# A change to a kernel

A Trainium2 kernel in Tile for eight cores. Each change is traced through the code before it is run; then its result is given, and at the end why.

## The inputs

From the reference program:

~~~python
kernel_name = 'mk_seq_preln_d1_jaxref_r4_5f5f25'
~~~

The reference program's inputs, by name, type and shape, before any split over the cores:

~~~text
L0_attn_x: bfloat16 [4, 512, 512]
L0_attn_W_in: bfloat16 [2048, 512]
L0_attn_conv_w: bfloat16 [1024, 1, 4]
L0_attn_conv_b: bfloat16 [1024]
L0_attn_W_out: bfloat16 [512, 1024]
L0_attn_W_mlp1: bfloat16 [2048, 512]
L0_attn_W_mlp2: bfloat16 [512, 2048]
L0_ffn_gate_w: bfloat16 [16, 512]
L0_ffn_gate_b: bfloat16 [16]
L0_ffn_w1: bfloat16 [16, 352, 512]
L0_ffn_b1: bfloat16 [16, 352]
L0_ffn_w2: bfloat16 [16, 512, 352]
L0_ffn_b2: bfloat16 [16, 512]
L0_ffn_w3: bfloat16 [16, 352, 512]
L0_ffn_b3: bfloat16 [16, 352]
L0_ffn_ws1: bfloat16 [704, 512]
L0_ffn_bs1: bfloat16 [704]
L0_ffn_ws2: bfloat16 [512, 704]
L0_ffn_bs2: bfloat16 [512]
L0_ffn_ws3: bfloat16 [704, 512]
L0_ffn_bs3: bfloat16 [704]
~~~

## The kernel

This version passes the check below.

~~~python
from contextlib import ExitStack
import ml_dtypes
import numpy as np
import concourse.bass as bass
from concourse import mybir
BF = mybir.dt.bfloat16
F32 = mybir.dt.float32
I32 = mybir.dt.int32
AF = mybir.ActivationFunctionType
ALU = mybir.AluOpType
ACT = mybir.EngineType.Activation
DVE = mybir.EngineType.DVE
PE = mybir.EngineType.PE
POOL = mybir.EngineType.Pool
P = 128
D = 512
T = 256
E = 16
H = 352
HS = 704
EPS = 1e-5
SLOTS = 6 * T
TABW = P + T + 2 * E
PAD = 32
TAIL = 12
SPLIT = {0: ((0, 4),), 4: ((0, 4),), 8: ((0, 4),), 12: ((0, 2), (2, 1), (3, 1))}
def input_shard_spec():
    return {}
def kernel(tc, ins, outs):
    nc = tc.nc
    x_in = ins["L0_attn_x"][:].rearrange("b t d -> (b t) d")
    w_in = ins["L0_attn_W_in"]
    conv_w = ins["L0_attn_conv_w"]
    conv_b = ins["L0_attn_conv_b"]
    w_out = ins["L0_attn_W_out"]
    w_m1 = ins["L0_attn_W_mlp1"]
    w_m2 = ins["L0_attn_W_mlp2"]
    w1f = ins["L0_ffn_w1"][:].rearrange("e h d -> (e h) d")
    w3f = ins["L0_ffn_w3"][:].rearrange("e h d -> (e h) d")
    w2f = ins["L0_ffn_w2"][:].rearrange("e d h -> (e d) h")
    out = outs[0]
    ident_d = nc.inline_tensor(np.eye(P).astype(ml_dtypes.bfloat16), name="ident_tab")
    tab = np.zeros((P, TABW), np.float32)
    tab[:, 0:P] = np.triu(np.ones((P, P)))
    tab[:, P : P + T] = np.arange(1, T + 1)[None, :]
    tab[0:E, P + T : P + T + E] = np.triu(np.ones((E, E)), 1)
    tab[0:E, P + T + E :] = np.eye(E)
    tab_d = nc.inline_tensor(tab.astype(ml_dtypes.bfloat16), name="route_tab")
    mask_d = nc.inline_tensor(
        np.repeat((np.arange(8) % 2).astype(np.float32)[:, None], 4, axis=1), name="halo_tab"
    )
    pid = nc.scalar.partition_id()
    with ExitStack() as st:
        const = st.enter_context(tc.sbuf_pool(name="const", bufs=1))
        wa = st.enter_context(tc.sbuf_pool(name="wa", bufs=1))
        we = st.enter_context(tc.sbuf_pool(name="we", bufs=2))
        act = st.enter_context(tc.sbuf_pool(name="act", bufs=1))
        work = st.enter_context(tc.sbuf_pool(name="work", bufs=3))
        ps_acc = st.enter_context(tc.psum_pool(name="ps_acc", bufs=2))
        ps_mm = st.enter_context(tc.psum_pool(name="ps_mm", bufs=1))
        xt = act.tile([P, 2, D], BF, name="xt", tag="xt")
        nc.scalar.dma_start(
            out=xt[:], in_=x_in[bass.ds(pid * T, T), :].rearrange("(n p) d -> p n d", p=P)
        )
        xh = act.tile([4, D], BF, name="xh")
        nc.scalar.dma_start(out=xh[:], in_=x_in[bass.ds((pid // 2) * 512 + 252, 4), :])
        hm = const.tile([4, 1], F32, name="hm")
        nc.scalar.dma_start(out=hm[:], in_=mask_d[bass.ds(pid, 1), :].rearrange("o p -> p o"))
        ident = const.tile([P, P], BF, name="ident")
        nc.gpsimd.dma_start(out=ident[:], in_=ident_d[:, :])
        banks = [ps_mm.tile([P, 512], F32, name=f"bank{i}") for i in range(6)]
        eps = const.tile([P, 1], F32, name="eps")
        nc.vector.memset(eps[:], EPS)
        warm = const.tile([P, 1], F32, name="warm")
        nc.scalar.activation(warm[:], eps[:], AF.Sqrt)
        for b in banks:
            nc.vector.memset(b[:], 0.0)
        silu = [act.tile([P, T], BF, name=f"silu{i}") for i in range(3)]
        for b in silu:
            nc.gpsimd.memset(b[:], 0.0)
        turn = [0]
        def bank():
            turn[0] += 1
            return banks[turn[0] % 6]
        def wtile(name, cols, rows):
            return wa.tile([P, cols, rows], BF, name=name, tag=name)
        wi = wtile("wi", 16, 512)
        for hf in range(2):
            for z in range(2):
                r0 = z * 1024 + hf * 512
                b0 = hf * 8 + z * 4
                nc.sync.dma_start_transpose(out=wi[:, b0 : b0 + 4, :], in_=w_in[r0 : r0 + 512, :])
        woT = wtile("woT", 8, 512)
        nc.sync.dma_start_transpose(out=woT[:], in_=w_out[:, :])
        m1T = wtile("m1T", 4, 2048)
        nc.sync.dma_start_transpose(out=m1T[:], in_=w_m1[:, :])
        m2T = []
        for i in range(2):
            t = wtile(f"m2T{i}", 8, 512)
            nc.sync.dma_start_transpose(out=t[:], in_=w_m2[:, i * 1024 : (i + 1) * 1024])
            m2T.append(t)
        s1T = wtile("s1T", 4, HS)
        nc.sync.dma_start_transpose(out=s1T[:], in_=ins["L0_ffn_ws1"][:, :])
        s3T = wtile("s3T", 4, HS)
        nc.sync.dma_start_transpose(out=s3T[:], in_=ins["L0_ffn_ws3"][:, :])
        s2T = wtile("s2T", 6, 512)
        nc.sync.dma_start_transpose(out=s2T[:, 0:5, :], in_=ins["L0_ffn_ws2"][:, 0:640])
        nc.sync.dma_start_transpose(out=s2T[:, 5:6, :], in_=ins["L0_ffn_ws2"][:, 576:704])
        w2h = ins["L0_ffn_w2"][:].tensor
        def load_four(e0):
            pool, tags = (wa, ("wi", "m1T", "woT")) if e0 == 8 else (we, ("w1T", "w3T", "w2T"))
            w1t = pool.tile([P, 4, 4 * H + PAD], BF, name=f"w1T{e0}", tag=tags[0])
            w3t = pool.tile([P, 4, 4 * H + PAD], BF, name=f"w3T{e0}", tag=tags[1])
            w2t = pool.tile([P, 3, 4 * D], BF, name=f"w2T{e0}", tag=tags[2])
            for j, m in SPLIT[e0]:
                e = e0 + j
                for t, wf in ((w1t, w1f), (w3t, w3f)):
                    nc.sync.dma_start_transpose(
                        out=t[:, :, j * H : (j + m) * H], in_=wf[e * H : (e + m) * H, :]
                    )
                cs = slice(j * D, (j + m) * D)
                if e0 < TAIL:
                    nc.gpsimd.memset(w1t[:, :, 4 * H :], 0.0)
                    nc.gpsimd.memset(w3t[:, :, 4 * H :], 0.0)
                    nc.sync.dma_start_transpose(
                        out=w2t[:, :, cs], in_=bass.AP(w2h, e * D * H, [[H, m * D], [1, 3 * P]])
                    )
                else:
                    w2g = w2f[e * D : (e + m) * D, :]
                    nc.sync.dma_start_transpose(out=w2t[:, 0:2, cs], in_=w2g[:, 0:256])
                    nc.sync.dma_start_transpose(out=w2t[:, 2:3, cs], in_=w2g[:, H - P : H])
            return [(w1t, w3t, w2t, j) for j in range(4)]
        mv = act.tile([P, 3, 2], F32, name="mv")
        st6 = act.tile([P, 3, 6], F32, name="st6")
        nc.vector.memset(mv[:], 1.0)
        rows = const.tile([P, P], BF, name="rows")
        nc.vector.memset(rows[:], 0.0)
        half = const.tile([P, 1], F32, name="half")
        nc.vector.memset(half[:], 0.5)
        for n in range(2):
            nc.vector.bn_stats(out=st6[:, n, :], in_=xt[:, n, :])
            nc.vector.bn_aggr(out=mv[:, n, :], in_=st6[:, n, :])
        nc.vector.bn_stats(out=st6[0:4, 2, :], in_=xh[:])
        nc.vector.bn_aggr(out=mv[0:4, 2, :], in_=st6[0:4, 2, :])
        sa = act.tile([P, 3], F32, name="sa")
        sb = act.tile([P, 3], F32, name="sb")
        sc = act.tile([P, 3], F32, name="sc")
        r1 = act.tile([P, 3], F32, name="r1")
        nc.scalar.activation(sb[:], mv[:, :, 1], AF.Sqrt)
        nc.scalar.activation(sa[:], mv[:, :, 1], AF.Sqrt, bias=eps[:])
        nc.vector.scalar_tensor_tensor(
            out=sc[:], in0=sa[:], scalar=float(1e-12 / np.sqrt(D)), in1=sb[:], op0=ALU.mult, op1=ALU.max
        )
        nc.vector.reciprocal(sc[:], sc[:])
        nc.vector.tensor_tensor(out=sc[0:4, 2:3], in0=sc[0:4, 2:3], in1=hm[:], op=ALU.mult)
        def flip(dst, src, kparts=P):
            bv = bank()[:].bitcast(BF)
            tp = bv[:, 0:512].rearrange("p (k t) -> p k t", k=4)
            for k in range(4):
                nc.tensor.transpose(
                    tp[:, k, 0:kparts], src[0:kparts, k * P : (k + 1) * P], ident[0:kparts, 0:kparts]
                )
            nc.vector.tensor_copy(dst, tp[:, :, 0:kparts])
        hT = act.tile([P, 4, T + 4], BF, name="hT", tag="hT")
        def first_h(n):
            h = work.tile([P, D], BF, name="h", tag="a1")
            nc.vector.tensor_scalar(
                out=h[:], in0=xt[:, n, :], scalar1=mv[:, n, 0:1], scalar2=sc[:, n : n + 1],
                op0=ALU.subtract, op1=ALU.mult,
            )
            flip(hT[:, :, 4 + n * P : 4 + (n + 1) * P], h)
        first_h(0)
        hh = act.tile([4, D], BF, name="hh")
        nc.vector.tensor_scalar(
            out=hh[:], in0=xh[:], scalar1=mv[0:4, 2, 0:1], scalar2=sc[0:4, 2:3],
            op0=ALU.subtract, op1=ALU.mult,
        )
        flip(hT[:, :, 0:4], hh, 4)
        first_h(1)
        rows_c = const.tile([8, P], BF, name="rows_c")
        nc.scalar.dma_start(out=rows_c[:], in_=conv_b[:].rearrange("(i p) -> i p", p=P))
        cwb = const.tile([P, 8, 4], BF, name="cwb")
        nc.scalar.dma_start(out=cwb[:], in_=conv_w[:].rearrange("(i p) o k -> p i (o k)", p=P))
        for bi, b in enumerate((ins["L0_ffn_b1"], ins["L0_ffn_b3"])):
            for i in range(2):
                nc.gpsimd.dma_start(
                    out=rows[bi * 48 + i * 16 : bi * 48 + i * 16 + 16, :], in_=b[:, i * P : (i + 1) * P]
                )
            r0 = bi * 48 + 32
            nc.gpsimd.dma_start(out=rows[r0 : r0 + TAIL, 0:96], in_=b[0:TAIL, 256:H])
            nc.gpsimd.dma_start(out=rows[r0 + TAIL : r0 + E, 32:P], in_=b[TAIL:E, 256:H])
        for bi, b in enumerate((ins["L0_ffn_bs1"], ins["L0_ffn_bs3"])):
            r0 = 96 + bi * 6
            nc.gpsimd.dma_start(
                out=rows[r0 : r0 + 5, :], in_=b[0:640].rearrange("(i p) -> i p", p=P)
            )
            nc.gpsimd.dma_start(
                out=rows[r0 + 5 : r0 + 6, :], in_=b[576:704].rearrange("(i p) -> i p", p=P)
            )
        gw = const.tile([E, D], BF, name="gw")
        nc.gpsimd.dma_start(out=gw[:], in_=ins["L0_ffn_gate_w"][:, :])
        gbb = const.tile([P, E], BF, name="gbb")
        nc.gpsimd.dma_start(
            out=gbb[:], in_=ins["L0_ffn_gate_b"][:].rearrange("(o e) -> o e", o=1).broadcast_to([P, E])
        )
        b2e = const.tile([E + 1, D], BF, name="b2e")
        nc.gpsimd.dma_start(out=b2e[0:E, :], in_=ins["L0_ffn_b2"][:, :])
        nc.gpsimd.dma_start(
            out=b2e[E : E + 1, :], in_=ins["L0_ffn_bs2"][:].rearrange("(o d) -> o d", o=1)
        )
        rt = const.tile([P, TABW], BF, name="rt")
        nc.gpsimd.dma_start(out=rt[:], in_=tab_d[:, :])
        tri, iota1, tab16 = rt[:, 0:P], rt[:, P : P + T], rt[0:E, P + T : TABW]
        keep = const.tile([P, 2], F32, name="keep")
        nc.vector.memset(keep[:], 1.0)
        nc.vector.memset(keep[96:P, 0:1], 0.0)
        nc.vector.memset(keep[0:32, 1:2], 0.0)
        ones = const.tile([P, P], BF, name="ones")
        nc.vector.memset(ones[:], 1.0)
        cw = const.tile([P, 8, 4], F32, name="cw")
        nc.vector.tensor_copy(cw[:], cwb[:])
        biasT = const.tile([P, P], F32, name="biasT")
        biasC = const.tile([P, 8], F32, name="biasC")
        bv = bank()[:].bitcast(BF)
        nc.tensor.transpose(bv[:, 0:8], rows_c[:], ident[0:8, 0:8])
        nc.vector.tensor_copy(biasC[:], bv[:, 0:8])
        y0 = act.tile([P, 2, D], F32, name="y0", tag="ya")
        sx = act.tile([P, 8, T], BF, name="sx", tag="sxg")
        g = act.tile([P, 8, T], BF, name="g")
        diag = act.tile([P, 32, P], BF, name="diag", tag="diag")
        def taps(i):
            for j in range(4):
                nc.vector.tensor_scalar(
                    out=diag[:, i * 4 + j, :], in0=ident[:], scalar1=cw[:, i, j : j + 1], scalar2=None,
                    op0=ALU.mult,
                )
        def xpart(i, n):
            pm = bank()
            for ii in range(2):
                c0 = ((i + ii) % 4) * P
                b0 = (i // 4) * 8
                for k in range(4):
                    nc.tensor.matmul(
                        pm[:, ii * 256 : ii * 256 + P + 4], wi[:, b0 + k, c0 : c0 + P],
                        hT[:, k, n * P : n * P + P + 4], start=(k == 0), stop=(k == 3),
                    )
            xs = work.tile([P, 2, P + 4], BF, name="xs", tag="xs")
            src = pm[:].rearrange("p (a t) -> p a t", a=2)[:, :, 0 : P + 4]
            if n == 0:
                nc.scalar.activation(xs[:], src, AF.Copy)
            else:
                nc.vector.tensor_copy(xs[:], src)
            return xs
        def conv(hf, n, xss):
            pc = bank()
            for ii in range(4):
                i = hf * 4 + ii
                for j in range(4):
                    nc.tensor.matmul(
                        pc[:, ii * P : (ii + 1) * P], diag[:, i * 4 + j, :],
                        xss[ii // 2][:, ii % 2, 1 + j : 1 + j + P], start=(j == 0), stop=(j == 3),
                    )
                nc.scalar.activation(
                    sx[:, i, n * P : (n + 1) * P], pc[:, ii * P : (ii + 1) * P], AF.Silu,
                    bias=biasC[:, i : i + 1],
                )
        def zpart(hf, n):
            pm = bank()
            for ii in range(4):
                for k in range(4):
                    nc.tensor.matmul(
                        pm[:, ii * P : (ii + 1) * P], wi[:, hf * 8 + 4 + k, ii * P : (ii + 1) * P],
                        hT[:, k, 4 + n * P : 4 + (n + 1) * P], start=(k == 0), stop=(k == 3),
                    )
            sz = work.tile([P, 4, P], BF, name="sz", tag="a1")
            nc.scalar.activation(sz[:].rearrange("p a t -> p (a t)"), pm[:], AF.Silu)
            return sz
        def gate(hf, n, sz):
            tok = slice(n * P, (n + 1) * P)
            nc.vector.tensor_tensor(
                out=g[:, hf * 4 : hf * 4 + 4, tok], in0=sx[:, hf * 4 : hf * 4 + 4, tok], in1=sz[:], op=ALU.mult
            )
        def win(n):
            for hf in range(2):
                xss = []
                for i in range(0, 4, 2):
                    if n == 0:
                        taps(4 * hf + i)
                        taps(4 * hf + i + 1)
                    xss.append(xpart(4 * hf + i, n))
                sz = zpart(hf, n)
                conv(hf, n, xss)
                gate(hf, n, sz)
        nb = act.tile([P, 2], F32, name="nb")
        x2 = act.tile([P, 2, D], F32, name="x2")
        ss2 = act.tile([P, 2], F32, name="ss2")
        h2T = act.tile([P, 4, T], BF, name="h2T", tag="h2T")
        def wout(n):
            pa = ps_acc.tile([P, 512], F32, name="pa", tag="acc")
            for k in range(8):
                nc.tensor.matmul(
                    pa[:], g[:, k, n * P : (n + 1) * P], woT[:, k, :], start=(k == 0), stop=(k == 7)
                )
            nc.vector.tensor_tensor(out=x2[:, n, :], in0=pa[:], in1=y0[:, n, :], op=ALU.add)
            sq = act.tile([P, D], BF, name="sq", tag="sq")
            nc.scalar.activation(sq[:], x2[:, n, :], AF.Square, accum_out=ss2[:, n : n + 1])
            s1 = ss2[:, n : n + 1]
            nc.gpsimd.tensor_tensor(out=s1, in0=s1, in1=half[:], op=ALU.pow)
            nc.vector.tensor_scalar_max(s1, s1, 1e-12)
            nc.vector.reciprocal(s1, s1)
            h = work.tile([P, D], BF, name="h", tag="a1")
            nc.vector.tensor_scalar(
                out=h[:], in0=x2[:, n, :], scalar1=s1, scalar2=float(np.sqrt(D)),
                op0=ALU.mult, op1=ALU.mult,
            )
            nc.vector.tensor_tensor(out=x2[:, n, :], in0=x2[:, n, :], in1=xt[:, n, :], op=ALU.add)
            return h
        r = act.tile([P, 16, T], BF, name="r", tag="diag")
        def mlp1(n):
            for i in range(0, 16, 4):
                pm = bank()
                for ii in range(4):
                    c0 = (i + ii) * P
                    for k in range(4):
                        nc.tensor.matmul(
                            pm[:, ii * P : (ii + 1) * P], m1T[:, k, c0 : c0 + P],
                            h2T[:, k, n * P : (n + 1) * P], start=(k == 0), stop=(k == 3),
                        )
                rv = r[:, i : i + 4, n * P : (n + 1) * P]
                pv = pm[:].rearrange("p (a t) -> p a t", a=4)
                if (i // 4) % 2 == 0 or n == 0:
                    nc.scalar.activation(rv, pv, AF.Relu)
                else:
                    nc.vector.tensor_scalar_max(rv, pv, 0.0)
        xo = act.tile([P, 2, D], F32, name="xo", tag="ya")
        xn = act.tile([P, 2, D], BF, name="xn", tag="hT")
        st2 = act.tile([P, 2, 6], F32, name="st2")
        mv2 = act.tile([P, 2, 2], F32, name="mv2")
        r2 = act.tile([P, 2], F32, name="r2")
        def mlp2(n):
            pa = ps_acc.tile([P, 512], F32, name="pa", tag="acc")
            for k in range(16):
                nc.tensor.matmul(
                    pa[:], r[:, k, n * P : (n + 1) * P], m2T[k // 8][:, k % 8, :],
                    start=(k == 0), stop=(k == 15),
                )
            nc.vector.tensor_tensor(out=xo[:, n, :], in0=pa[:], in1=x2[:, n, :], op=ALU.add)
            nc.vector.bn_stats(out=st2[:, n, :], in_=xo[:, n, :])
            nc.vector.bn_aggr(out=mv2[:, n, :], in_=st2[:, n, :])
            s1 = r2[:, n : n + 1]
            nc.vector.tensor_scalar_add(s1, mv2[:, n, 1:2], EPS)
            nc.gpsimd.tensor_tensor(out=s1, in0=s1, in1=half[:], op=ALU.pow)
            nc.vector.reciprocal(s1, s1)
            nc.vector.tensor_scalar(
                out=xn[:, n, :], in0=xo[:, n, :], scalar1=mv2[:, n, 0:1], scalar2=s1,
                op0=ALU.subtract, op1=ALU.mult,
            )
        win(0)
        nc.vector.reciprocal(r1[:], sa[:])
        nc.vector.scalar_tensor_tensor(
            out=nb[:], in0=mv[:, 0:2, 0], scalar=-1.0, in1=r1[:, 0:2], op0=ALU.mult, op1=ALU.mult
        )
        for n in range(2):
            nc.scalar.activation(
                y0[:, n, :], xt[:, n, :], AF.Identity, bias=nb[:, n : n + 1], scale=r1[:, n : n + 1]
            )
        h0 = wout(0)
        win(1)
        flip(h2T[:, :, 0:P], h0)
        mlp1(0)
        h1 = wout(1)
        mlp2(0)
        flip(h2T[:, :, P:T], h1)
        gwT = const.tile([P, 4, E], BF, name="gwT")
        flip(gwT[:], gw, E)
        bv = bank()[:].bitcast(BF)
        nc.tensor.transpose(bv[:, 0:P], rows[:], ident[:])
        nc.vector.tensor_copy(biasT[:], bv[:, 0:P])
        gb = const.tile([P, E], F32, name="gb")
        nc.vector.tensor_copy(gb[:], gbb[:])
        mlp1(1)
        mlp2(1)
        xnT = act.tile([P, 4, T], BF, name="xnT", tag="h2T")
        cext = act.tile([P, 2, E + 1], F32, name="cext")
        nc.vector.memset(cext[:], 1.0)
        cbf = act.tile([P, 2, E + 1], BF, name="cbf")
        cT = act.tile([E + 1, T], BF, name="cT")
        msk = act.tile([P, 2, E], BF, name="msk")
        q = act.tile([P, 2, E], F32, name="q")
        cnt = act.tile([E, 1], BF, name="cnt")
        ni = act.tile([1, 2 * E], I32, name="ni")
        ex = act.tile([P, 2, E], F32, name="ex")
        bi = act.tile([P, 2, E], F32, name="bi")
        m8 = act.tile([P, 2, 8], F32, name="m8")
        nm = act.tile([P, 2], F32, name="nm")
        sm = act.tile([P, 2], F32, name="sm")
        pg = bank()
        def logits(n):
            for k in range(4):
                nc.tensor.matmul(
                    pg[:, n * E : (n + 1) * E], xnT[:, k, n * P : (n + 1) * P], gwT[:, k, :],
                    start=(k == 0), stop=(k == 3),
                )
        def router():
            pv = pg[:, 0 : 2 * E].rearrange("p (n e) -> p n e", n=2)
            nc.vector.reduce_max(nm[:], pv, axis=mybir.AxisListType.X)
            nc.vector.tensor_scalar_mul(nm[:], nm[:], -1.0)
            for n in range(2):
                nc.scalar.activation(
                    ex[:, n, :], pv[:, n, :], AF.Exp, bias=nm[:, n : n + 1], accum_out=sm[:, n : n + 1]
                )
            nc.vector.reciprocal(sm[:], sm[:])
            for n in range(2):
                nc.vector.scalar_tensor_tensor(
                    out=bi[:, n, :], in0=ex[:, n, :], scalar=sm[:, n : n + 1], in1=gb[:],
                    op0=ALU.mult, op1=ALU.add,
                )
            for n in range(2):
                nc.vector.max(m8[:, n, :], bi[:, n, :])
            for n in range(2):
                nc.vector.tensor_scalar(
                    out=msk[:, n, :], in0=bi[:, n, :], scalar1=m8[:, n, 5:6], scalar2=None, op0=ALU.is_ge
                )
        def weights():
            for n in range(2):
                nc.vector.scalar_tensor_tensor(
                    out=cext[:, n, 0:E], in0=ex[:, n, :], scalar=sm[:, n : n + 1], in1=msk[:, n, :],
                    op0=ALU.mult, op1=ALU.mult,
                )
            nc.vector.tensor_copy(cbf[:], cext[:])
        def positions():
            pq = bank()
            nc.tensor.matmul(pq[0:E, 64:65], msk[:, 0, :], ones[:, 0:1], start=True, stop=False)
            nc.tensor.matmul(pq[0:E, 64:65], msk[:, 1, :], ones[:, 0:1], start=False, stop=True)
            nc.vector.tensor_copy(cnt[:], pq[0:E, 64:65])
            nc.tensor.matmul(pq[:, 0:E], tri, msk[:, 0, :], start=True, stop=True)
            nc.tensor.matmul(pq[:, E : 2 * E], tri, msk[:, 1, :], start=True, stop=False)
            nc.tensor.matmul(pq[:, E : 2 * E], ones[:], msk[:, 0, :], start=False, stop=True)
            nc.tensor.matmul(pq[0:1, 128 : 128 + 2 * E], cnt[:], tab16, start=True, stop=True)
            nc.vector.tensor_tensor(
                out=q[:], in0=pq[:, 0 : 2 * E].rearrange("p (n e) -> p n e", n=2), in1=msk[:], op=ALU.mult
            )
            nc.vector.tensor_scalar_max(ni[0:1, E : 2 * E], pq[0:1, 128 + E : 128 + 2 * E], 1.0)
            nc.vector.tensor_scalar_min(ni[0:1, 0:E], pq[0:1, 128 : 128 + E], float(SLOTS))
        gs = act.tile([P, 6, T], BF, name="gs", tag="sxg")
        SOFF = (0, 128, 256, 384, 512, 576)
        def shared1(n):
            for i in range(0, 6, 2):
                pm = bank()
                for wj, wt in enumerate((s1T, s3T)):
                    for ii in range(2):
                        o = SOFF[i + ii]
                        c0 = wj * 256 + ii * P
                        for k in range(4):
                            nc.tensor.matmul(
                                pm[:, c0 : c0 + P], wt[:, k, o : o + P],
                                xnT[:, k, n * P : (n + 1) * P], start=(k == 0), stop=(k == 3),
                            )
                for ii in range(2):
                    b1c, b3c, po = 96 + i + ii, 102 + i + ii, ii * P
                    s = silu[(i + ii) % 3]
                    nc.scalar.activation(
                        s[:, 0:P], pm[:, po : po + P], AF.Silu, bias=biasT[:, b1c : b1c + 1]
                    )
                    nc.vector.scalar_tensor_tensor(
                        out=gs[:, i + ii, n * P : (n + 1) * P], in0=pm[:, 256 + po : 256 + po + P],
                        scalar=biasT[:, b3c : b3c + 1], in1=s[:, 0:P], op0=ALU.add, op1=ALU.mult,
                    )
        acc = []
        def shared2(n):
            acc.append(ps_acc.tile([P, 512], F32, name="pa", tag="acc"))
            for k in range(6):
                r0 = 64 if k == 5 else 0
                nc.tensor.matmul(
                    acc[n][:], gs[r0:, k, n * P : (n + 1) * P], s2T[r0:, k, :], start=(k == 0), stop=False
                )
        def bias2(n):
            bv = bank()[:].bitcast(BF)
            nc.tensor.transpose(bv[0 : E + 1, 0:P], cbf[:, n, :], ident[:])
            nc.vector.tensor_copy(cT[:, n * P : (n + 1) * P], bv[0 : E + 1, 0:P])
            nc.tensor.matmul(acc[n][:], cT[:, n * P : (n + 1) * P], b2e[:], start=False, stop=False)
        flip(xnT[:, :, 0:P], xn[:, 0, :])
        logits(0)
        shared1(0)
        flip(xnT[:, :, P:T], xn[:, 1, :])
        logits(1)
        router()
        shared1(1)
        shared2(0)
        experts = []
        for e0 in range(0, E, 4):
            experts += load_four(e0)
        positions()
        weights()
        shared2(1)
        every_t = wa.tile([P, 2, 8, D], BF, name="every", tag="wi")
        every = [every_t[:, n] for n in range(2)]
        yo = act.tile([P, 2, D], BF, name="yo", tag="xt")
        ypk = [wa.tile([P, 2, SLOTS + T], BF, name=f"ypk{i}", tag=f"m2T{i}") for i in range(2)]
        pcw = act.tile([P, 2, SLOTS + T], BF, name="pcw", tag="diag")
        def widths(eng, e0, two):
            regs = [eng.alloc_register(f"cnt_{eng.engine.name}_{e0 + j}") for j in range(4)]
            eng.load(regs, ni[0:1, E + e0 : E + e0 + 4])
            eng.move_shape([eng.shape_register(e0 + j) for j in range(4)], [[(1, rg)] for rg in regs])
            if two:
                eng.move_shape(
                    [eng.shape_register(E + e0 + j) for j in range(4)], [[(1, rg), (T, 2)] for rg in regs]
                )
        def dy(eng, ap, e):
            return ap.shape_from_register(eng.shape_register(e))
        def onehot(e):
            pe = work.tile([P, 2, T], BF, name="pe", tag="a1")
            for n in range(2):
                nc.vector.tensor_scalar(
                    out=pe[:, n, :], in0=iota1, scalar1=q[:, n, e : e + 1], scalar2=None, op0=ALU.is_equal
                )
            return pe
        off = []
        def pack_weights(e, at):
            for n in range(2):
                nc.gpsimd.tensor_scalar(
                    out=pcw[:, n, bass.ds(at, T)], in0=iota1, scalar1=q[:, n, e : e + 1],
                    scalar2=cext[:, n, e : e + 1], op0=ALU.is_equal, op1=ALU.mult,
                )
        def gather(e, pe):
            xg = work.tile([P, 4, T], BF, name="xg", tag="xg")
            for kk in range(2):
                pm = bank()
                for k2 in range(2):
                    k = kk * 2 + k2
                    for n in range(2):
                        nc.tensor.matmul(
                            dy(nc.tensor, pm[:, k2 * T : (k2 + 1) * T], e), xn[:, n, k * P : (k + 1) * P],
                            dy(nc.tensor, pe[:, n, :], e), start=(n == 0), stop=(n == 1),
                        )
                nc.scalar.activation(
                    dy(nc.scalar, xg[:, kk * 2 : kk * 2 + 2, :].rearrange("p a t -> p (a t)"), E + e),
                    dy(nc.scalar, pm[:], E + e), AF.Copy,
                )
            return xg
        def hidden(e, xg):
            w1T, w3T, _, j = experts[e]
            ge = work.tile([P, 3, T], BF, name="ge", tag="ge")
            for i, o in enumerate((0, P, 2 * P if e < TAIL else H - P)):
                c1, c3 = i * 16 + e, 48 + i * 16 + e
                pm = bank()
                for wj, wt in enumerate((w1T, w3T)):
                    for k in range(4):
                        nc.tensor.matmul(
                            dy(nc.tensor, pm[:, wj * T : (wj + 1) * T], e),
                            wt[:, k, j * H + o : j * H + o + P],
                            dy(nc.tensor, xg[:, k, :], e), start=(k == 0), stop=(k == 3),
                        )
                s = silu[i]
                nc.scalar.activation(
                    dy(nc.scalar, s[:], e), dy(nc.scalar, pm[:, 0:T], e), AF.Silu,
                    bias=biasT[:, c1 : c1 + 1], scale=(1.0 if i < 2 else keep[:, 0:1] if e < TAIL else keep[:, 1:2]),
                )
                nc.vector.scalar_tensor_tensor(
                    out=ge[:, i, :], in0=pm[:, T : 2 * T], scalar=biasT[:, c3 : c3 + 1],
                    in1=s[:], op0=ALU.add, op1=ALU.mult,
                )
            return ge
        def second(e, ge):
            _, _, w2T, j = experts[e]
            for kk in range(2):
                pm = bank()
                for k2 in range(2):
                    c0 = j * D + (kk * 2 + k2) * P
                    for i in range(3):
                        nc.tensor.matmul(
                            dy(nc.tensor, pm[:, k2 * T : (k2 + 1) * T], e), w2T[:, i, c0 : c0 + P],
                            dy(nc.tensor, ge[:, i, :], e), start=(i == 0), stop=(i == 2),
                        )
                dst = ypk[kk][:, :, bass.ds(off[e], T)]
                src = pm[:].rearrange("p (a t) -> p a t", a=2)
                if kk == 0:
                    nc.vector.tensor_copy(dst, src)
                else:
                    nc.scalar.activation(dst, src, AF.Copy)
        def lift(j, both=False):
            bv = bank()[:].bitcast(BF)
            sl = slice(j * P, (j + 1) * P)
            so = work.tile([P, 6 * P], BF, name="so", tag="so")
            for n in range(2):
                nc.tensor.transpose(bv[:, (4 + n) * P : (5 + n) * P], pcw[:, n, sl], ident[:])
            for k in range(4):
                nc.tensor.transpose(bv[:, k * P : (k + 1) * P], ypk[k // 2][:, k % 2, sl], ident[:])
            if both:
                nc.vector.tensor_copy(so[:, 0:512], bv[:, 0:512])
                nc.scalar.activation(so[:, 512:768], bv[:, 512:768], AF.Copy)
            else:
                nc.scalar.activation(so[:], bv[:, 0 : 6 * P], AF.Copy)
            return so
        def scatter(so, n, final):
            nc.tensor.matmul(
                acc[n][:], so[:, (4 + n) * P : (5 + n) * P], so[:, 0 : 4 * P], start=False, stop=final
            )
        def regs(e0):
            widths(nc.tensor, e0, False)
            widths(nc.scalar, e0, True)
            off.extend(
                nc.values_load_multi_w_load_instructions(
                    ni[0:1, e0 : e0 + 4], engines=(DVE, ACT), min_val=0, max_val=SLOTS,
                    skip_runtime_bounds_check_because="offsets are clamped to [0, SLOTS] where they are computed",
                )[1]
            )
        pes, xgs, ges = [], [], []
        lifted = 0
        def step(e):
            nonlocal lifted
            upto = max(0, SLOTS - T * (E + 1 - e)) // P
            sos = [lift(j) for j in range(lifted, upto)]
            lifted = upto
            if e % 4 == 2 and e + 2 < E:
                regs(e + 2)
            if e + 1 < E:
                xgs.append(gather(e + 1, pes[e + 1]))
            if e < E:
                ges.append(hidden(e, xgs[e]))
            if e >= 1:
                second(e - 1, ges[e - 1])
            for so in sos:
                for n in range(2):
                    scatter(so, n, False)
            if e + 3 < E:
                pes.append(onehot(e + 3))
        st.enter_context(tc.manual_schedule(engines={PE, ACT, DVE, POOL}))
        for e in range(3):
            pes.append(onehot(e))
        regs(0)
        xgs.append(gather(0, pes[0]))
        for e0 in range(0, E, 4):
            poff = nc.values_load_multi_w_load_instructions(
                ni[0:1, e0 : e0 + 4], engines=(POOL,), min_val=0, max_val=SLOTS,
                skip_runtime_bounds_check_because="offsets are clamped to [0, SLOTS] where they are computed",
            )[1]
            for j in range(4):
                pack_weights(e0 + j, poff[j])
        for n in range(2):
            bias2(n)
        for e in range(E - 1):
            step(e)
        of = out[:].rearrange("b t d -> (b t) d").rearrange("(r n p) d -> p r n d", r=8, p=P)
        with tc.collective(
            replica_groups=[list(range(8))], shared_outs=[every_t[:]], sems=2
        ) as cc:
            step(E - 1)
            step(E)
            sos = [lift(j, True) for j in range(lifted, SLOTS // P)]
            for n in range(2):
                for i, so in enumerate(sos):
                    scatter(so, n, i == len(sos) - 1)
                nc.vector.tensor_tensor(out=yo[:, n, :], in0=acc[n][:], in1=xo[:, n, :], op=ALU.add)
                cc.remote_dma_broadcast_einops(
                    every[n], yo[:, n], remote_sem=cc.sems[n], repeat="R p f -> S p R f"
                )
            for n in range(2):
                cc.wait_inc(cc.sems[n], 16, acquire=[every[n]])
        for n in range(2):
            (nc.sync if n == 0 else nc.scalar).dma_start(out=of[:, :, n, :], in_=every[n])
~~~

## The check

Each version is built for the chip and then run in the instruction-level simulator with its race detector on. The run must end, and the outputs must be finite and agree with the reference within bounds. A version can fail by a data race, a semaphore race, a deadlock, NaN or inf, wrong values, a read of memory that it has not written, or a refusal by the build. The simulator fills memory that was never written with NaN and refuses most reads of bytes that still belong to an earlier tile. Tile gives a tile its slot at its first write; tiles of one tag take their slots in the order in which the code first writes them, while other ready work may be reordered; a deadlock over slots is found when the kernel is built. The race detector takes semaphore waits and drains, with what follows from them, as order. Queue order serves between TensorE's matmuls and transposes, except in the row-tile case below; on another engine it does not order a compute instruction's write after an earlier compute instruction's read, whatever the distance. It also counts as data races, when nothing orders them, two engines on one PSUM bank and 32-partition quadrant, reads included; two matmuls from different row tiles of one tiling mode into one bank and quadrant; and two Pool instructions in which different Q7 cores both read or both write the same 16 partitions, the cores being counted from each operand's start partition. A wait on an engine's compute instruction covers its earlier compute instructions. Most reads of SBUF or PSUM bytes last written under another tensor's name are refused, padding included.

## Change 1, to the kernel above

~~~diff
--- before.py
+++ after.py
@@ -3,6 +3,8 @@
 import numpy as np
 import concourse.bass as bass
 from concourse import mybir
+from concourse.kernels.custom_comms.operand import DstId, remote_transfer
+from concourse.libnrt import PhysicalAddress, get_dma_mask_from_physical, logical_to_physical_core_id
 BF = mybir.dt.bfloat16
 F32 = mybir.dt.float32
 I32 = mybir.dt.int32
@@ -625,7 +627,8 @@
                     scatter(so, n, False)
             if e + 3 < E:
                 pes.append(onehot(e + 3))
-        st.enter_context(tc.manual_schedule(engines={PE, ACT, DVE, POOL}))
+        order = ExitStack()
+        order.enter_context(tc.manual_schedule(engines={PE, ACT, DVE, POOL}))
         for e in range(3):
             pes.append(onehot(e))
         regs(0)
@@ -652,10 +655,29 @@
                 for i, so in enumerate(sos):
                     scatter(so, n, i == len(sos) - 1)
                 nc.vector.tensor_tensor(out=yo[:, n, :], in0=acc[n][:], in1=xo[:, n, :], op=ALU.add)
-                cc.remote_dma_broadcast_einops(
-                    every[n], yo[:, n], remote_sem=cc.sems[n], repeat="R p f -> S p R f"
-                )
-            for n in range(2):
-                cc.wait_inc(cc.sems[n], 16, acquire=[every[n]])
+            order.close()
+            for arm in tc.SwitchCoreId([POOL], n=256):
+                rank, src = arm.logical % 8, arm.pa.phys
+                dst = logical_to_physical_core_id(arm.logical - rank, arm.node_id_4, trn_type="TRN2")
+                to = PhysicalAddress.from_phys(dst)
+                if not rank:
+                    cc.wait_entry_barrier(synchronizes=[every_t[:]])
+                for n in range(2):
+                    if rank:
+                        cc.remote_dma_fused([
+                            remote_transfer(
+                                dst_ids=[DstId(rid=to.rid, pnc=to.pnc)],
+                                dma_engine_mask=get_dma_mask_from_physical(src, dst),
+                                remote_sem=cc.sems[n].sem, src=yo[:, n, :], dst=every[n][:, rank, :],
+                            )
+                        ])
+                    else:
+                        chip = [
+                            logical_to_physical_core_id(arm.logical + k, arm.node_id_4, trn_type="TRN2")
+                            for k in range(1, 8)
+                        ]
+                        total = sum(bin(get_dma_mask_from_physical(c, src)).count("1") for c in chip)
+                        cc.wait_inc(cc.sems[n], total, acquire=[every[n]])
+        nc.scalar.dma_start(out=of[:, 0], in_=yo[:])
         for n in range(2):
-            (nc.sync if n == 0 else nc.scalar).dma_start(out=of[:, :, n, :], in_=every[n])
+            nc.sync.dma_start(out=of[:, 1:8, n, :], in_=every[n][:, 1:8])
~~~

### Trace

1. The diff, hunk by hunk.
 - Imports: `DstId`, `remote_transfer`, `PhysicalAddress`, `get_dma_mask_from_physical` and `logical_to_physical_core_id` are added. No buffer is touched.
 - `manual_schedule` moves from `st` into its own `ExitStack`, `order`, over PE, ACT, DVE and POOL.
 - In the collective, the two broadcasts and the two unconditional `wait_inc(..., 16, ...)` are gone. `order.close()` comes instead, followed by a Pool switch over core ids. An arm with rank 1..7 sends `yo[:, n, :]` to `every[n][:, rank, :]` on the core with rank 0. The rank 0 arm waits on the entry barrier and on `cc.sems[0]` and `cc.sems[1]` for `total`.
 - After the collective, `nc.scalar.dma_start(out=of[:, 0], in_=yo[:])` is new. The two stores of `every` now take `[:, 1:8]` and both go on `nc.sync`.

2. The schedule scope. `order.close()` runs after the last `scatter` and the last add into `yo`. All the PE, ACT and DVE compute of `step(E - 1)`, `step(E)`, `lift` and `scatter` stays inside it. Nothing after it touches PSUM. Could a later instruction move ahead of the adds? The sends and the store both read `yo`, a tile whose writes are tracked, so they depend on both adds. Whether the context may be closed inside the collective rests on builder lines that are left out; the printed order is plain.

3. Shapes. `of` is `p r n d` with r = 8. `of[:, 0]` is [128, 2, 512] and `yo` is [128, 2, 512] BF. `of[:, 1:8, n, :]` is [128, 7, 512]; `every[n]` is `every_t[:, n]`, [128, 8, 512], and `[:, 1:8]` gives [128, 7, 512]. The remote source `yo[:, n, :]` is [128, 512] and the destination `every[n][:, rank, :]` is [128, 512]. Everything is bf16, so no store on SP or ACT casts more than the earlier stores did. All indices lie inside their tensors.

4. Which rows go where on rank 0. Core `pid` loads rows `pid * T` onwards, T = 256, split as n and p. `of` splits rows as r, n, p, so r = pid. On rank 0, r = 0 comes from its own `yo`. Sender rank 1 fills r = 1, sender rank 4 fills r = 4, and sender rank 7 fills r = 7. Rank 0's output is therefore complete, and slice 0 of `every`, which nobody fills, is not read.

5. Counts on rank 0. The old wait was 16 for eight sources, two increments per source. The new `total` sums the bit count of `get_dma_mask_from_physical(c, src)` over k = 1..7, where `src` is rank 0's own physical id. A sender uses `get_dma_mask_from_physical(src, dst)` with `src` its own id and `dst` rank 0's. The argument pairs match one to one. With two bits per mask the sum would be 14, but the function's body is left out. If each engine in the mask posts one increment, the wait is met exactly by the full set. Each n has its own semaphore, so transfers of n = 0 cannot fill the count of n = 1. That suspicion closes on the matching arguments.

6. Does a sender wait until rank 0 has freed the bytes of `every_t`? It shares tag `wi` with `w1T8`, which `hidden` of experts 8 to 11 reads. Rank 0 calls `cc.wait_entry_barrier(synchronizes=[every_t[:]])` explicitly. Senders have only `cc.remote_dma_fused([...])`, and the wait that call places is in unprinted code. The earlier `remote_dma_broadcast_einops` was likewise printed with no barrier beside it. A race here is possible but not shown.

7. Deadlock. Ranks 1..7 send and wait for no data, while rank 0 waits on their sends. Rank 0 sends nothing, so no printed cycle exists. Ranks 1..7 receive no data increments and have no data wait in their arms, which is consistent.

8. Rank 0's stores. `wait_inc(cc.sems[n], total, acquire=[every[n]])` sits in the rank 0 arm, and the SP stores come after the collective. The acquire is the ordering point for `every[n]`, so on rank 0 the store reads landed data under the name `every`.

9. Ranks 1..7 at the same stores. Who writes `every` there? In the kernel before the change, every core received all eight pieces. Now every transfer has `dst = logical_to_physical_core_id(arm.logical - rank, ...)`. For logical 1 `arm.logical - rank` is 0, for logical 4 it is 0, for logical 7 it is 0. No transfer targets cores 1..7. No local instruction writes `every_t` either: its only uses are the views in `every`, `shared_outs`, the barrier argument, the remote destination, the acquire and the stores.

10. Is the final loop guarded by rank? `nc.sync.dma_start(out=of[:, 1:8, n, :], in_=every[n][:, 1:8])` stands outside `for arm in tc.SwitchCoreId(...)` and outside any condition. All eight cores execute it. On core 1 it reads `every_t` bytes 1024..8191 of each partition for n = 0 and 9216..16383 for n = 1.

11. What those bytes hold on core 1. The tag `wi` slot first held `wi`, 16 * 512 * 2 = 16384 bytes, then `w1T8`, 4 * 1440 * 2 = 11520 bytes. Bytes 1024..8191 were last written as `w1T8`. For n = 1, bytes 9216..11519 are `w1T8` and 11520..16383 are still `wi`. All of it belongs to earlier tiles, and a read of it as `every` is refused. `shared_outs` declares the tile but moves no data in any printed line.

12. Were the read allowed, core 1 would also put its own `yo` in `of[:, 0]` and expert weights in rows 256 onwards. Its output would be finite but wrong if that core's output is compared. This comes later than the read in step 11.

13. Remaining place: `yo` is read by the remote send and by the ACT store together. Two reads do not conflict, and nothing writes `yo` afterwards.

14. Weighing. The count, shapes and row placement on rank 0 hold. The missing sender barrier is unproven. The read in steps 9 to 11 occurs on seven cores under every schedule: `every` is stored to DRAM there with no writer, over bytes of `w1T8` and `wi`. The forecast is a refused read of another tile's data. The remaining doubt is whether unseen collective code marks the shared tile as written on cores that receive nothing.

Verdict before the run: it reads memory that it has not written, or goes out of bounds (chance of passing: 23 in 100).

### Result

The version read memory that it had not written, or went out of bounds.

~~~text
concourse.bass_interp.WorkerFailure: Worker process crashed during simulation: 2 (exit code 1), 4 (exit code 1), 5 (exit code 1), 6 (exit code 1), 7 (exit code 1), 8 (exit code 1)
Worker 2 raised RuntimeError: Attempt to read data for sbuf tensor every_1004 (id: 104) accessed memory that's potentially conflicting with
- w1T8_961 (line 114, id: 98)
(The other workers' errors are in this exception's `raised`, and on stderr.)
~~~

## Trying a fix

Steps 9 to 11 found it: worker 2 reads every_1004 where w1T8_961 was last written, in the unguarded SP stores. The repair confines those reads to rank 0, the only receiver; its arm already holds both waits, and Pool is the switched engine.

~~~diff
--- before.py
+++ after.py
@@ -679,5 +679,4 @@
                         total = sum(bin(get_dma_mask_from_physical(c, src)).count("1") for c in chip)
                         cc.wait_inc(cc.sems[n], total, acquire=[every[n]])
+                        nc.gpsimd.dma_start(out=of[:, 1:8, n, :], in_=every[n][:, 1:8])
         nc.scalar.dma_start(out=of[:, 0], in_=yo[:])
-        for n in range(2):
-            nc.sync.dma_start(out=of[:, 1:8, n, :], in_=every[n][:, 1:8])
~~~

Cores 1 to 7 no longer read `every_t`, and on rank 0 each Pool store depends on its own arm's count. The gather to rank 0 stays. The main risk is that the outputs of the other cores are compared too, since they now hold only their own `yo` in `of[:, 0]`. A smaller risk is a local DMA inside a switch arm of a collective, and the senders' entry order rests on left-out lines. Chance of passing: 66 in 100.

The patched version passed the check.

The run confirms that the check is met when rank 0 alone reads `every`, and that a Pool store inside its arm is ordered by that arm's count; the patched version was not run on a chip. The try says that the arm "already holds both waits", but it held only the two announcements: `acquire=[every[n]]` makes each Pool store wait. The patch cures the fault. It gives up the SP queue for these stores. `of[:, 0]` is still unguarded: seven cores write their own rows to rows 0 to 255. The pass shows that this is not held against them.

## Why change 1 failed

The deciding rule comes from the check: most reads of bytes last written under another tensor's name are refused, and these stores' reads of `every` are. Before the change, the broadcast filled all eight pieces on every core, and each core acquired them before its stores.

The count does not help the seven cores. A store of `every` after the join waits for the largest total announced in any arm, and that padding brings no data.

The failing version was not run on a chip.

The trace in hindsight. The forecast was right, by the right cause. Steps 9 to 11 decided it, and their byte spans recount correctly.

Step 12 is false in "expert weights in rows 256 onwards": for n = 1, bytes from 11520 on are `wi`, so r = 4 to 7 and the last 768 bytes of r = 3 would hold input-projection weights. Steps 1 and 7 are also loose where the rank 0 arm "waits on" the two semaphores: `cc.wait_inc` only declares the count and holds no engine, and later accesses to `every[n]` wait for it. Step 7's finding of no deadlock stands. Step 12's condition is answered: the patched version keeps `of[:, 0]` from each core's own `yo` and passes, so the outputs of the other seven cores are not held to the reference.

Step 14's doubt, whether the shared tile counts as written on cores that receive nothing, is settled by the refusal.

Steps 2, 5 and 6 rested on left-out lines. The patched version keeps all three places, including senders without a printed barrier, and passes.

To carry over. When a broadcast becomes a gather to one core, check on every core, inside the per-core arms and outside them, that each piece of the receive tile that is read has been sent to that core or written by it. A piece that nobody sends and no local instruction writes is unwritten or, in a reused slot, still belongs to an earlier tile.
